# Gated cross-attention followed by a quantised gated feed-forward layer

A Trainium2 kernel in raw Bass, and a series of changes to it. Each change is traced through the code, then its result is given.

Five engine programs run side by side and are ordered only by counting semaphores. The first phase normalises `x` and projects the queries in four groups of four batches. The second phase streams the 16 context batches through three `ct` buffers, forming `v_all` and the split keys in `k_all`. Attention, which starts before that phase ends, loads queries and keys into four `qs`/`ks` slots, with slot 3 laid over the finished context tiles. In it PE forms scores, DVE takes row maxima, SP stores the turned maxima back as extra rows of `qs`, and ACT evaluates the exponentials. Meanwhile Pool quantises the feed-forward weights, which a last loop over 13 token tiles uses.

## The inputs

The reference program's inputs, by name, type and shape:

~~~text
x: float32 [16, 100, 512]
ctx_2048: float32 [16, 361, 512]
mask_BxS2_bf1: bool [16, 361]
g_xattn: float32 [1]
g_ffn: float32 [1]
L0_xattn_Wq: float32 [512, 512]
L0_xattn_Wk: float32 [512, 128]
L0_xattn_Wv: float32 [512, 128]
L0_xattn_Wo: float32 [512, 512]
L0_ffn_w_gate: float32 [2048, 512]
L0_ffn_w_up: float32 [2048, 512]
L0_ffn_w_down: float32 [512, 2048]
L0_ffn_ln_weight: float32 [2048]
~~~

## The kernel

This version passes the check below. Parts that the changes do not touch are left out, as marked.

~~~python
from contextlib import ExitStack
import concourse.bass as bass
from concourse import mybir
F32 = mybir.dt.float32
F32R = mybir.dt.float32r
BF16 = mybir.dt.bfloat16
U8 = mybir.dt.uint8
U16 = mybir.dt.uint16
ALU = mybir.AluOpType
ACT = mybir.ActivationFunctionType
AX_X = mybir.AxisListType.X
P = 128
B, SQ, D = 16, 100, 512
SK = 361
SKP = SK + 1
CT_BUFS = 3
G, HPG, DH = 4, 4, 32
H = G * HPG
HQ = HPG * SQ
C = D // P
CTW = C * SK + 1
F = 2048
FC = F // P
NJ = F // 512
T = B * SQ
NT, TAIL = T // P, T % P
KT = 121
KT_AT = [0, 120, 240]
KT_USED = [120, 120, 121]
UNITS = len(KT_AT) * G
PAIRS = H // 2
ROWS_S = 3 * DH + 5
ROWS = ROWS_S + 2
XG = 4
WCH = 3 * C
QCH = 1024
QN = WCH * F // QCH
MASKED = float(2 ** 100)
ROUND = float(1.5 * 2 ** 23)
MIDDLE = 2 ** 14
LN_EPS, Q_EPS, RMS_EPS = 1e-5, 1e-5, 1e-6
ABS_EARLY = 4
ABS_AT = {0: 2, 1: 3, 2: 4, 4: 5, 6: 6, 8: 7, 10: 8, 11: 9, 13: 10, 14: 11}
SCORES_AT = {8 + i: (i // 4, 2 * (i % 4)) for i in range(8)}
QK_STEPS = {5: 0, 9: 1, 13: 2}
SLOTS = 4
LATE_SLOT = 3
STEPS = B + 2
STORED_K = 2 * SKP * 4
QUANT_BYTES = QCH * 2
NORMALISE_BEHIND = {3: (0, 1), 5: (2,)}
BEHIND = {0: [("t", 2, 4), ("t", 2, 5), ("pv", 2, 0), ("turn", 1, 0), ("t", 2, 6), ("t", 2, 7)],
          1: [("t", 2, 8)],
          2: [("t", 2, 9), ("t", 2, 10)],
          3: [("t", 2, 11), ("pv", 2, 1)],
          4: [("t", 1, 0)],
          5: [("t", 1, 1), ("t", 1, 2), ("pv", 2, 2)],
          6: [("t", 1, 3)],
          7: []}
def flamingo_block(nc, x, ctx_t, mask, gates, wq, wk, wv, wo, w_ffn, ln_w, alibi_q, alibi_k, eye, out):
    base = (nc.sbuf_base + 31) // 32 * 32
    place = [base]
    def at(offset, name, shape, dt):
        return nc.alloc_sbuf_tensor_at(name, shape, dt, offset=offset)
    def size(shape, dt):
        n = 2 if dt == BF16 else 4
        for s in shape[1:]:
            n *= s
        return (n + 31) // 32 * 32
    def new(name, shape, dt):
        t = at(place[0], name, shape, dt)
        place[0] += size(shape, dt)
        return t
    def over(start, *specs):
        got = []
        for name, shape, dt in specs:
            got.append(at(start, name, shape, dt))
            start += size(shape, dt)
        return got, start
# ... lines 80 to 83 left out
    r_w = place[0]
    w_q = new("w_q", [P, WCH, F], BF16)
    r_o = place[0]
    o_t = new("o_t", [P, HPG, T], F32)
    r_v = place[0]
    v_all = new("v_all", [KT, B, 3 * P], F32)
    r_c = place[0]
    ct = [new(f"ct{i}", [P, CTW], F32) for i in range(CT_BUFS)]
    cth0 = new("cth0", [P, CTW], F32R)
    ctl0 = new("ctl0", [P, CTW], F32R)
# ... lines 94 to 99 left out
    r_a = place[0]
    (qs_late, ks_late), r_wo = over(r_c, ("qs_late", [ROWS, G, HQ], F32R), ("ks_late", [ROWS, G, SKP], F32R))
    qs = [qs_late if i == LATE_SLOT else new(f"qs{i}", [ROWS, G, HQ], F32R) for i in range(SLOTS)]
    ks = [ks_late if i == LATE_SLOT else new(f"ks{i}", [ROWS, G, SKP], F32R) for i in range(SLOTS)]
    r_p = place[0]
    p_t = new("p_t", [KT, UNITS, HQ], F32)
# ... lines 106 to 154 left out
    def cols(n):
        used[0] += n
        assert used[0] <= small.shape[1]
        return small[:, used[0] - n:used[0]]
# ... lines 159 to 174 left out
    q_scratch = nc.dram_tensor("q_scratch", [B, 2, P, HQ], F32, kind="Internal").ap()
    m_scratch = nc.dram_tensor("m_scratch", [B, SK], F32, kind="Internal").ap()
# ... lines 177 to 179 left out
    with ctx:
        def psum(name, shape):
            return ctx.enter_context(nc.psum_tensor(name, shape, F32))
        def sem(name):
            return ctx.enter_context(nc.semaphore(name))
# ... lines 185 to 240 left out
        def pairs_loop(eng, first, count, step):
            with eng.Fori(0, count // 2) as i:
                for j in range(2):
                    step(i * 2 + (first + j), (first + j) % 2, i + (first + j) // 2)
        def abs_buffer(n):
            return n % 2 if n < ABS_EARLY else 2 + n % 2
        def abs_count(n):
            return (n if n < ABS_EARLY else n - ABS_EARLY) // 2 + 1
        def qk_count(b):
            return 96 * (b // SLOTS + 1) + (32 if b % SLOTS == LATE_SLOT else 0)
        def ffn_steps(eng, step):
            for t in range(3):
                step(t, t % 2, t // 2)
            pairs_loop(eng, 3, 6, step)
            for t, rows in ((9, (P, P, P)), (10, (P, P, TAIL)), (11, (P, TAIL, 0)), (12, (TAIL, 0, 0))):
                step(t, t % 2, t // 2, *rows)
        block = ctx.enter_context(nc.Block())
        @block.sync
        def _(sp):
            def load_x(s):
                if s >= 2:
                    sp.wait_ge(xt_done, (s - 1) * C)
                sp.dma_start(xt[s % 2][:, :, :], x[s * XG:(s + 1) * XG].rearrange("b q d -> q b d")).then_inc(x_in[s % 2], 16)
            for k in range(XG):
                sp.dma_start(xt[0][:, k, :], x[k]).then_inc(x_first[k], 16)
            for dst, src in ((ident[:, :], eye), (gate_in, gates.rearrange("(a n) -> a n", a=1).broadcast_to([P, 2])),
                             (aq_f[96:101, :, :], alibi_q), (ak_f[96:103, :, :], alibi_k), (mask_u[:, :], mask)):
                sp.dma_start(dst, src).then_inc(const_in, 16)
            sp.dma_start(wq_f[:, :, :], wq).then_inc(wq_in, 16)
# ... lines 270 to 277 left out
            def store_q(s):
                sp.wait_ge(qh_ready, (s + 1) * HPG)
                sp.wait_ge(ql_ready, (s + 1) * HPG)
                for k in range(XG):
                    sp.dma_start(q_scratch[s * XG + k].rearrange("t p n -> p t n"),
                                 qhl[s % 2][:, k, :, :].bitcast(F32)).then_inc(q_stored[s % 2], 16)
            def load_ct(b):
                if b >= CT_BUFS:
                    sp.wait_ge(v_done, b - CT_BUFS + 1)
                    sp.wait_ge(ctl_ready, b - CT_BUFS + 1)
                sp.dma_start(ct[b % CT_BUFS][:, 0:C * SK], ctx_t[b].rearrange("(p c) s -> p (c s)", p=P)).then_inc(ct_in[b % CT_BUFS], 16)
            for s in range(B // XG):
                store_q(s)
                if s == 0:
                    sp.wait_ge(pads_set, 1)
                if s < CT_BUFS:
                    load_ct(s)
            def load_qk(b):
                slot = b % SLOTS
                q, n = q_scratch[b:b + 1], "o t (d g) n -> (o t d) g n"
                for rows, src in ((qs[slot][0:2 * DH], q), (qs[slot][2 * DH:3 * DH], q[:, 0:1])):
                    sp.dma_start(rows.bitcast(F32), src.rearrange(n, g=G)).then_inc(qk_in[slot], 16)
                for third, part in enumerate((0, 0, 1)):
                    sp.dma_start(ks[slot][DH * third:DH * (third + 1)].bitcast(F32),
                                 k_all[:, b, part, :].bitcast(F32)).then_inc(qk_in[slot], 16)
                sp.dma_start(ks[slot][100:101, :, 0:SK].bitcast(F32),
                             m_scratch[b:b + 1].rearrange("(o g) n -> o g n", g=1).broadcast_to([1, G, SK])).then_inc(qk_in[slot], 16)
            for b in range(B):
                if b + CT_BUFS < B:
                    load_ct(b + CT_BUFS)
                if b in QK_STEPS:
                    i = QK_STEPS[b]
                    if i == 0:
                        sp.wait_ge(mask_stored, 16)
                        sp.wait_ge(alibi_set, 6)
                        for k in range(2):
                            sp.wait_ge(q_stored[k], 16 * (B // 2))
                    sp.wait_ge(kl_ready, i + 1)
                    load_qk(i)
            def store_max(b):
                sp.wait_ge(nm_ready, b + 1)
                for part in range(2):
                    sp.dma_start(qs[b % SLOTS][ROWS_S + part:ROWS_S + part + 1, :, :].bitcast(F32).rearrange("p g (h q) -> p (g h) q", h=HPG),
                                 nm_t[H * part:H * part + H, :].bitcast(F32)).then_inc(nm_in, 16)
            def attention_step(b):
                if b == 1:
                    store_max(0)
                    sp.wait_ge(kl_ready, B)
                    store_max(1)
                    for to, start in ((qs_late[96:101], qs[0][96:101]), (ks_late[96:103], ks[0][96:103])):
                        sp.dma_start(to.bitcast(F32), start.bitcast(F32)).then_inc(qk_in[LATE_SLOT], 16)
                    sp.wait_ge(qk_in[LATE_SLOT], 32)
                    load_qk(LATE_SLOT)
                elif b > 2:
                    store_max(b - 1)
                if 2 <= b < B - 2:
                    sp.wait_ge(st_done, (b - 1) * UNITS)
                    load_qk(b + 2)
                if b == 8:
                    sp.dma_start(wo_f[:, :, :], wo).then_inc(wo_in, 16)
            def load_xb(t, par, rows=P):
                if not (isinstance(t, int) and t < 2):
                    sp.wait_ge(x1_ready, t - 1)
                sp.dma_start(xb[par][0:rows, :], x_rows[bass.ds(t * P, rows)]).then_inc(xb_in[par], 16)
            for b in range(1, B + 1):
                attention_step(b)
                if b == 14:
                    sp.wait_ge(pv_done, 36)
                    load_xb(0, 0)
                    load_xb(1, 1)
            sp.wait_ge(quant_done, QN)
            sp.dma_start(lnw[:, :], ln_w.rearrange("(a n) -> a n", a=1).broadcast_to([P, F])).then_inc(lnw_in, 16)
            def store_out(t, par, rows=P):
                sp.wait_ge(out_ready, t + 1)
                sp.dma_start(out_rows[bass.ds(t * P, rows)], ob[par][0:rows, :]).then_inc(out_stored[par], 16)
            def ffn_step(t, par, turn):
                load_xb(t + 2, par)
                store_out(t, par)
# ... lines 356 to 363 left out
        def _(pool):
            def passed():
                pool.sem_inc(pool_passed, 1)
            def x_rstd(s, par, turn):
                pool.wait_ge(mv_done, (s + 1) * XG)
                passed()
                nc.gpsimd.tensor_scalar(var_eps[par][0:SQ, :], mv[par][0:SQ, 1:2 * XG:2], LN_EPS, None, ALU.add).then_inc(var_set, 1)
                pool.wait_ge(var_set, s + 1)
                nc.gpsimd.tensor_tensor(rstd[par][0:SQ, :], var_eps[par][0:SQ, :],
                                        minus_half[0:SQ, :].broadcast_to([SQ, XG]), ALU.pow).then_inc(rstd_set, 1)
            def constant_rows(i):
                pool.wait_ge(const_in, 80)
                pool.wait_ge(rstd_set, i + 2)
                nc.gpsimd.tensor_copy(qs[i][96:101, :, :], aq_f[96:101, :, :]).then_inc(alibi_set, 1)
                nc.gpsimd.tensor_copy(ks[i][96:103, :, :], ak_f[96:103, :, :]).then_inc(alibi_set, 1)
                pool.wait_ge(alibi_set, 2 * i + 2)
            pool.wait_ge(consts_set, 1)
            for s in range(B // XG):
                x_rstd(s, s % 2, s // 2)
                if s > 0:
                    constant_rows(s - 1)
            pool.wait_ge(alibi_set, 6)
            pool.wait_ge(v_done, B - 2)
            def load_quant(n):
                nc.gpsimd.dma_start(quant_in[n % 2][:, :], w_ffn[n // 2, :, n % 2 * QCH:(n % 2 + 1) * QCH]).then_inc(quant_loaded[n % 2], 16)
            def quantise(n):
                buf = quant_in[n % 2][:, :]
                pool.wait_ge(quant_loaded[n % 2], (n // 2 + 1) * 16)
                nc.gpsimd.tensor_scalar(buf, buf, w_scale[:, n // 8:n // 8 + 1], ROUND, ALU.mult, ALU.add).then_inc(quant_step, 1)
                pool.wait_ge(quant_step, n * 2 + 1)
                nc.gpsimd.tensor_scalar(buf, buf, ROUND + 1.0, ROUND - 1.0, ALU.min, ALU.max).then_inc(quant_step, 1)
                pool.wait_ge(quant_step, n * 2 + 2)
                b = min((QUANT_BYTES * (n + 1) - 1) // STORED_K, B - 1)
                pool.wait_ge(qk_in[b % SLOTS], qk_count(b))
                nc.gpsimd.tensor_scalar(w_q[:, n // 2, n % 2 * QCH:(n % 2 + 1) * QCH], buf, -ROUND, 1.0, ALU.add, ALU.mult).then_inc(quant_done, 1)
                if n + 2 < QN:
                    pool.wait_ge(quant_done, n + 1)
                    load_quant(n + 2)
            load_quant(0)
            load_quant(1)
            pool.wait_ge(w_scale_set, 1)
            for n in range(QN):
                quantise(n)
            def ln_rstd(t, rows=P):
                pool.wait_ge(ln_step, t * 2 + 2)
                passed()
                nc.gpsimd.tensor_scalar(f_ve[0:rows], f_mv[0:rows, 1:2], LN_EPS, None, ALU.add).then_inc(f_rstd_set, 1)
                pool.wait_ge(f_rstd_set, t * 2 + 1)
                nc.gpsimd.tensor_tensor(f_rstd[0:rows], f_ve[0:rows], minus_half[0:rows], ALU.pow).then_inc(f_rstd_set, 1)
            def o_low(t, rows=P):
                pool.wait_ge(oh_ready, t + 1)
                nc.gpsimd.tensor_tensor(ol[:, :, 0:rows], o_t[:, :, bass.ds(t * P, rows)], oh[:, :, 0:rows].bitcast(F32),
                                        ALU.subtract).then_inc(ol_ready, 1)
            def weigh(t, par, blocks, rows=P):
                for j in blocks:
                    if j == 0 and not (isinstance(t, int) and t < 2):
                        pool.wait_ge(y_turned, (t - 1) * 2)
                    pool.wait_ge(h_done, t * NJ + (j + 1))
                    c = slice(512 * j, 512 * j + 512)
                    nc.gpsimd.tensor_tensor(z[par][0:rows, c], h[0:rows, c], lnw[0:rows, c], ALU.mult).then_inc(z_done, 1)
            def rms(t, rows=P):
                pool.wait_ge(rms_sum_set, t + 1)
                passed()
                nc.gpsimd.tensor_scalar(f_var[0:rows], f_cc[0:rows], RMS_EPS, None, ALU.add).then_inc(rms_var_set, 1)
                pool.wait_ge(rms_var_set, t + 1)
                nc.gpsimd.tensor_tensor(f_r[0:rows], f_var[0:rows], minus_half[0:rows], ALU.pow).then_inc(rms_set, 1)
            def keep_x1(t, par, turn, rows=P):
                pool.wait_ge(x1_ready, t + 1)
                if not (isinstance(t, int) and t < 2):
                    pool.wait_ge(out_stored[par], turn * 16)
                passed()
                nc.gpsimd.tensor_copy(ob[par][0:rows, :], x1[par][0:rows, :]).then_inc(x1_kept, 1)
# ... lines 436 to 446 left out
            o_low(1)
            pool.wait_ge(lnw_in, 16)
            ffn_steps(pool, ffn_step)
        @block.scalar
        def _(act):
            def copy_high(dst, src, scale=1.0):
                return nc.scalar.activation(dst, src, ACT.Identity, scale=scale)
            def x_high(s):
                for c in range(C):
                    act.wait_ge(xt_done, s * C + (c + 1))
                    if c == 0 and s > 1:
                        act.wait_ge(q_done, (s - 1) * HPG)
                    copy_high(xh[s % 2][:, c, :], bank[c][:, 0:HQ]).then_inc(xh_ready, 1)
            def load_abs(n):
                if n >= 2 and n not in (ABS_EARLY, ABS_EARLY + 1):
                    act.wait_ge(abs_done, n - 1)
                if n in (ABS_EARLY, ABS_EARLY + 1):
                    act.wait_ge(q_stored[n % 2], 16 * (B // 2))
                buf = abs_buffer(n)
                act.dma_start(abs_bufs[buf][:, :], w_ffn[n]).then_inc(abs_loaded[buf], 16)
            def sum_abs(n):
                buf = abs_buffer(n)
                act.wait_ge(abs_loaded[buf], 16 * abs_count(n))
                nc.scalar.activation(abs_bufs[buf][:, :], abs_bufs[buf][:, :], ACT.Abs,
                                     accum_out=w_abs[:, n:n + 1]).then_inc(abs_done, 1)
            def q_high(s, heads):
                for h in heads:
                    act.wait_ge(q_done, s * HPG + (h + 1))
                    if h == 0 and s > 1:
                        act.wait_ge(q_stored[s % 2], 16 * XG * (s // 2))
                    copy_high(qhl[s % 2][:, :, 0, h * SQ:(h + 1) * SQ], bank4[h][:, 0:HQ].rearrange("p (b q) -> p b q", b=XG),
                              scale=float(DH) ** -0.5).then_inc(qh_ready, 1)
            def split_ctx(b):
                act.wait_ge(ct_in[b % CT_BUFS], 16 * (b // CT_BUFS + 1))
                if b >= 2:
                    act.wait_ge(k_done, b - 1)
                copy_high(cth[b % 2][:, :], ct[b % CT_BUFS][:, :]).then_inc(cth_ready, 1)
            act.wait_ge(wq_in, 16)
            copy_high(wq_h[:, :, :], wq_f[:, :, :]).then_inc(wq_high, 1)
            x_high(0)
            act.wait_ge(wkv_in, 32 * C)
            copy_high(wk_h[:, :, :], wk_f[:, :, :]).then_inc(wk_high, 1)
            act.wait_ge(const_in, 80)
            nc.scalar.activation(gate_t, gate_in, ACT.Tanh).then_inc(gate_done, 1)
            load_abs(0)
            load_abs(1)
            for s in range(B // XG):
                q_high(s, (0, 1))
                if s + 1 < B // XG:
                    x_high(s + 1)
                q_high(s, (2, 3))
                if 0 < s < 3:
                    sum_abs(s - 1)
                    load_abs(s + 1)
                if s == 2:
                    nc.scalar.preload_act_table_set("natural_log_exp_and_others")
                    act.wait_ge(pads_set, 1)
                    split_ctx(0)
            def ctx_step(b):
                if ABS_EARLY < ABS_AT.get(b, WCH) + 1 < WCH:
                    load_abs(ABS_AT[b] + 1)
                if b + 1 < B:
                    split_ctx(b + 1)
                act.wait_ge(v_done, b + 1)
                copy_high(v_all[:, b, :], bank[2 + b % 2][0:KT, 0:3 * P]).then_inc(v_ready, 1)
                act.wait_ge(k_done, b + 1)
                copy_high(k_all[:, b, 0, :], bank[b % 2][:, 0:SKP]).then_inc(kh_ready, 1)
                if b in ABS_AT:
                    sum_abs(ABS_AT[b])
            load_abs(ABS_EARLY)
            def exps(b, *units):
                for j in units:
                    act.wait_ge(st_done, b * UNITS + (j + 1))
                    if j % G == 0 and b > 0:
                        act.wait_ge(pv_done, b * 3 - (2 - j // G))
                    nc.scalar.activation(p_t[:, j, :], bank[j % 2][0:KT, 0:HQ], ACT.Exp).then_inc(exp_done, 1)
            def turned_max(b):
                act.wait_ge(nm_turned, b + 1)
                if b > 0:
                    act.wait_ge(nm_in, b * 32)
                copy_high(nm_t[:, :], wide[1][0:2 * H, 0, 400:400 + SQ]).then_inc(nm_ready, 1)
            def keep_pv(b):
                act.wait_ge(pv_done, b * 3 + 3)
                if b > 0:
                    act.wait_ge(newton_step, b * 2 - 1)
                nc.scalar.activation(sum_kept[:, :], bank[3][:, 0:HQ], ACT.Identity).then_inc(o_copied, 1)
                nc.scalar.activation(o_t[:, :, b * SQ:(b + 1) * SQ], bank[2][:, 0:HQ].rearrange("p (h q) -> p h q", h=HPG),
                                     ACT.Identity).then_inc(o_copied, 1)
            def log_sums(b):
                act.wait_ge(o_copied, b * 2 + 1)
                if not (isinstance(b, int) and b == 0):
                    act.wait_ge(o_ready, b)
                nc.scalar.activation(log_sum[:, :], sum_kept[:, :], ACT.Ln).then_inc(log_ready, 1)
            def inverse_sums(b):
                act.wait_ge(log_ready, b + 1)
                nc.scalar.activation(inv_sum[:, :], log_sum[:, :], ACT.Exp, scale=-1.0).then_inc(inv_ready, 1)
            def o_high(t, rows=P):
                if isinstance(t, int) and t < 2:
                    act.wait_ge(o_ready, 2 if t == 0 else B)
                if not (isinstance(t, int) and t == 0):
                    act.wait_ge(wo_done, t)
                copy_high(oh[:, :, 0:rows], o_t[:, :, bass.ds(t * P, rows)]).then_inc(oh_ready, 1)
            def xq_round(t, rows=P):
                act.wait_ge(scales_ready, t + 1)
                if not (isinstance(t, int) and t == 0):
                    act.wait_ge(xq_turned, t)
                nc.scalar.activation(xq_f[0:rows, :], xd[0:rows, :], ACT.Identity, bias=round_mid[0:rows],
                                     scale=f_s[0:rows]).then_inc(xq_rounded, 1)
            def xq_out(t, rows=P):
                act.wait_ge(xq_turned, t + 1)
                turned = (wide[1][:, 0, :] if isinstance(t, int) and t == 0 else bank[2][:, :]).bitcast(U16)
                nc.scalar.activation(xq[:, :, 0:rows], turned[:, 0:C * P].rearrange("p (c n) -> p c n", c=C)[:, :, 0:rows],
                                     ACT.Identity, bias=minus_mid).then_inc(xq_ready, 1)
            def attention_step(b):
                if b >= 2:
                    exps(b - 2, 4, 5)
                if b >= 3:
                    log_sums(b - 3)
                    inverse_sums(b - 3)
                if 2 <= b <= B:
                    turned_max(b - 1)
                if b == B + 1:
                    xq_round(0)
                if b >= 2:
                    exps(b - 2, 6, 7)
                if b == B + 1:
                    xq_out(0)
                if b >= 2:
                    exps(b - 2, 8, 9, 10, 11)
                if b <= B:
                    exps(b - 1, 0, 1, 2)
                if b >= 2:
                    keep_pv(b - 2)
                if b <= B:
                    exps(b - 1, 3)
            for b in range(B):
                ctx_step(b)
                if b == 12:
                    turned_max(0)
            for b in range(1, STEPS):
                attention_step(b)
                if b == 9:
                    act.wait_ge(wo_in, 16)
                    copy_high(wo_h[:, :, :], wo_f[:, :, :]).then_inc(wo_high, 1)
                if b == B - 2:
                    act.wait_ge(wo_low, 1)
                    o_high(0)
            log_sums(B - 1)
            inverse_sums(B - 1)
            def silu(t, par, j, rows=P):
                if j == 0:
                    act.wait_ge(c_ready, t * 3 + 1)
                act.wait_ge(gu_done, t * NJ + (j + 1))
                if not (isinstance(t, int) and t == 0 and j < 2):
                    act.wait_ge(h_done, t * NJ + (j - 1))
                nc.scalar.activation(silu_g[j % 2][0:rows, :], wide[j % 2][0:rows, 0, :], ACT.Silu,
                                     scale=f_cg[par][0:rows]).then_inc(silu_done, 1)
# ... lines 604 to 611 left out
            def y_round(t, par, rows=P):
                act.wait_ge(qs_ready, t + 1)
                for n in range(2):
                    half = z[par][0:rows, F // 2 * n:F // 2 * (n + 1)]
                    nc.scalar.activation(half, half, ACT.Identity, bias=round_mid[0:rows],
                                         scale=f_qs[par][0:rows]).then_inc(y_ready, 1)
            def yq_out(t, n, rows=P):
                act.wait_ge(y_turned, t * 2 + (n + 1))
                if n == 0 and not (isinstance(t, int) and t == 0):
                    act.wait_ge(down_done, t)
                nc.scalar.activation(yq[:, 8 * n:8 * n + 8, 0:rows],
                                     bank[2 + n][:, :].bitcast(U16).rearrange("p (c n) -> p c n", c=8)[:, :, 0:rows],
                                     ACT.Identity, bias=minus_mid).then_inc(yq_ready, 1)
            o_high(1)
            nc.scalar.preload_act_table_set("silu_and_others")
            def ffn_step(t, par, turn, rows=P, ahead=P, ahead2=P):
                behind = not (isinstance(t, int) and t == 0)
# ... lines 629 to 651 left out
        def _(dve):
# ... lines 653 to 657 left out
            nc.vector.memset(ones_keys[:, :], 1.0).then_inc(consts_set, 1)
            nc.vector.memset(ct[0][:, C * SK:CTW], 0.0)
            nc.vector.memset(ct[1][:, C * SK:CTW], 0.0)
            nc.vector.memset(ct[2][:, C * SK:CTW], 0.0).then_inc(pads_set, 1)
            def stats_x(s, par):
                if s > 0:
                    dve.wait_ge(x_in[par], 16 * ((s + 1) // 2))
                for k in range(XG):
                    if s == 0:
                        dve.wait_ge(x_first[k], 16)
                    nc.vector.bn_stats(bn6[par][0:SQ, 6 * k:6 * k + 6], xt[par][:, k, :]).then_inc(bn_done, 1)
                for k in range(XG):
                    dve.wait_ge(bn_done, XG * s + k + 1)
                    nc.vector.bn_aggr(mv[par][0:SQ, 2 * k:2 * k + 2], bn6[par][0:SQ, 6 * k:6 * k + 6]).then_inc(mv_done, 1)
            def norm_x(s, par):
                dve.wait_ge(rstd_set, s + 1)
                for k in range(XG):
                    nc.vector.tensor_scalar(xt[par][:, k, :], xt[par][:, k, :], mv[par][0:SQ, 2 * k:2 * k + 1],
                                            rstd[par][0:SQ, k:k + 1], ALU.subtract, ALU.mult).then_inc(xn_ready, 1)
            def x_low(s):
                for c in range(C):
                    dve.wait_ge(xh_ready, s * C + c + 1)
                    nc.vector.tensor_tensor(xl[s % 2][:, c, :], bank[c][:, 0:HQ], xh[s % 2][:, c, :].bitcast(F32), ALU.subtract).then_inc(xl_ready, 1)
            def q_low(s, heads):
                for h in heads:
                    dve.wait_ge(qh_ready, s * HPG + h + 1)
                    nc.vector.scalar_tensor_tensor(
                        out=qhl[s % 2][:, :, 1, h * SQ:(h + 1) * SQ], in0=bank4[h][:, 0:HQ].rearrange("p (b q) -> p b q", b=XG),
                        scalar=float(DH) ** -0.5, in1=qhl[s % 2][:, :, 0, h * SQ:(h + 1) * SQ].bitcast(F32),
                        op0=ALU.mult, op1=ALU.subtract).then_inc(ql_ready, 1)
            def ctx_low(b):
                dve.wait_ge(cth_ready, b + 1)
                nc.vector.tensor_tensor(ctl[b % 2][:, :], ct[b % CT_BUFS][:, :], cth[b % 2][:, :].bitcast(F32), ALU.subtract).then_inc(ctl_ready, 1)
            stats_x(0, 0)
            norm_x(0, 0)
            dve.wait_ge(wq_high, 1)
            nc.vector.tensor_tensor(wq_l[:, :, :], wq_f[:, :, :], wq_h[:, :, :].bitcast(F32), ALU.subtract).then_inc(wq_low, 1)
            x_low(0)
            stats_x(1, 1)
            norm_x(1, 1)
            dve.wait_ge(const_in, 80)
            nc.vector.tensor_scalar(mask_r[:, :], mask_u[:, :], -1.0, MASKED, ALU.add, ALU.mult).then_inc(mask_set, 1)
            dve.wait_ge(wk_high, 1)
            nc.vector.tensor_tensor(wk_l[:, :, :], wk_f[:, :, :], wk_h[:, :, :].bitcast(F32), ALU.subtract).then_inc(wk_low, 1)
            for s in range(B // XG):
                q_low(s, (0, 1))
                if s + 1 < B // XG:
                    x_low(s + 1)
                if s + 2 < B // XG:
                    stats_x(s + 2, s % 2)
                q_low(s, (2, 3))
                if s + 2 < B // XG:
                    norm_x(s + 2, s % 2)
                if s == 2:
                    ctx_low(0)
            def ctx_step(b):
                if b + 1 < B:
                    ctx_low(b + 1)
                dve.wait_ge(kh_ready, b + 1)
                nc.vector.tensor_tensor(k_all[:, b, 1, :], bank[b % 2][:, 0:SKP], k_all[:, b, 0, :].bitcast(F32), ALU.subtract).then_inc(kl_ready, 1)
            def weight_sums():
                dve.wait_ge(abs_done, WCH)
                nc.vector.tensor_reduce(w_sum, w_abs.rearrange("p (m c) -> p m c", m=3), AX_X, ALU.add).then_inc(wstat, 1)
            def weight_scales():
                dve.wait_ge(w_total, 1)
                nc.vector.tensor_scalar(w_mean, wide[1][:, 1, 400:403], 1.0 / (D * F), Q_EPS, ALU.mult, ALU.max).then_inc(wstat, 1)
                dve.wait_ge(wstat, 2)
                nc.vector.reciprocal(w_scale, w_mean).then_inc(w_scale_set, 1)
                nc.vector.tensor_scalar(w_g, w_mean[:, 0:1], 1.0 / 127.0, None, ALU.mult).then_inc(wstat, 1)
                nc.vector.tensor_scalar(w_u, w_mean[:, 1:2], 1.0 / 127.0, None, ALU.mult).then_inc(wstat, 1)
                dve.wait_ge(gate_done, 1)
                nc.vector.tensor_scalar(w_dg, w_mean[:, 2:3], gate_t[:, 1:2], 1.0 / 127.0, ALU.mult, ALU.mult).then_inc(wstat, 1)
            def largest_scores(b, u):
                dve.wait_ge(s_done, b * PAIRS + (u + 1))
                nc.vector.tensor_reduce(row_max[b % 2][:, 2 * u:2 * u + 2], wide[u % 2][0:SQ, :, 0:SK], AX_X, ALU.max).then_inc(s_maxed, 1)
            def split_max(b):
                dve.wait_ge(s_maxed, b * PAIRS + PAIRS)
                if b > 0:
                    dve.wait_ge(nm_turned, b)
                nc.vector.tensor_scalar(nm_q[:, 0:H], row_max[b % 2][:, :], -1.0, None, ALU.mult).then_inc(nm_split, 1)
                dve.wait_ge(nm_split, b * 2 + 1)
                nc.vector.scalar_tensor_tensor(out=nm_q[:, H:2 * H], in0=row_max[b % 2][:, :], scalar=-1.0,
                                               in1=nm_q[:, 0:H].bitcast(F32), op0=ALU.mult, op1=ALU.subtract).then_inc(nm_split, 1)
            def normalise(b, step):
                if step == 0:
                    dve.wait_ge(inv_ready, b + 1)
                    nc.vector.tensor_tensor(log_sum[:, :], sum_kept[:, :], inv_sum[:, :], ALU.mult).then_inc(newton_step, 1)
                elif step == 1:
                    dve.wait_ge(newton_step, b * 2 + 1)
                    nc.vector.scalar_tensor_tensor(out=log_sum[:, :], in0=log_sum[:, :], scalar=2.0, in1=inv_sum[:, :],
                                                   op0=ALU.subtract, op1=ALU.mult).then_inc(newton_step, 1)
                else:
                    dve.wait_ge(newton_step, b * 2 + 2)
                    o = o_t[:, :, bass.ds(b * SQ, SQ)]
                    nc.vector.scalar_tensor_tensor(out=o, in0=o, scalar=-1.0, in1=log_sum[:, :].rearrange("p (h q) -> p h q", h=HPG),
                                                   op0=ALU.mult, op1=ALU.mult).then_inc(o_ready, 1)
            for b in range(B):
                ctx_step(b)
                if b in SCORES_AT:
                    old, first = SCORES_AT[b]
                    for u in range(first, first + 2):
                        largest_scores(old, u)
                if b == 11:
                    split_max(0)
            split_max(1)
            weight_sums()
            weight_scales()
            for b in range(2, B):
                for u in range(PAIRS):
                    largest_scores(b, u)
                    if b >= 3:
                        for step in NORMALISE_BEHIND.get(u, ()):
                            normalise(b - 3, step)
                split_max(b)
                if b == 10:
                    dve.wait_ge(wo_high, 1)
                    nc.vector.tensor_tensor(wo_l[:, :, :], wo_f[:, :, :], wo_h[:, :, :].bitcast(F32), ALU.subtract).then_inc(wo_low, 1)
            def residual(t, par, turn, rows=P):
                r = slice(0, rows)
                dve.wait_ge(wo_done, t + 1)
                dve.wait_ge(xb_in[par], turn * 16 + 16)
                if not (isinstance(t, int) and t < 2):
                    dve.wait_ge(x1_kept, t - 1)
                product = wide[0][:, 0, :] if isinstance(t, int) and t == 0 else bank[0][:, :]
                nc.vector.scalar_tensor_tensor(out=x1[par][r, :], in0=product[r, :], scalar=gate_t[r, 0:1], in1=xb[par][r, :],
                                               op0=ALU.mult, op1=ALU.add).then_inc(x1_ready, 1)
            def x1_stats(t, par, rows=P):
                dve.wait_ge(x1_ready, t + 1)
                nc.vector.bn_stats(f_bn[0:rows], x1[par][0:rows, :]).then_inc(ln_step, 1)
            def x1_mean_var(t, rows=P):
                dve.wait_ge(ln_step, t * 2 + 1)
                dve.sem_inc(dve_passed, 1)
                nc.vector.bn_aggr(f_mv[0:rows], f_bn[0:rows]).then_inc(ln_step, 1)
            def center(t, par, rows=P):
                r = slice(0, rows)
                dve.wait_ge(ln_step, t * 2 + 2)
                if not (isinstance(t, int) and t == 0):
                    dve.wait_ge(xq_rounded, t)
                nc.vector.tensor_scalar(xd[r, :], x1[par][r, :], f_mv[r, 0:1], None, ALU.subtract).then_inc(xd_ready, 1)
            def xd_largest(t, rows=P):
                r = slice(0, rows)
                dve.wait_ge(xd_ready, t + 1)
                nc.vector.tensor_reduce(f_am[r], xd[r, :], AX_X, ALU.max, apply_absolute_value=True).then_inc(scale_step, 1)
# ... lines 801 to 810 left out
            def h_factors(t, par, rows=P):
                r = slice(0, rows)
                nc.vector.tensor_scalar(f_c[par][r], f_amc[r], w_u[r], None, ALU.mult).then_inc(c_ready, 1)
                dve.wait_ge(c_ready, t * 3 + 2)
                nc.vector.tensor_scalar(f_c2[par][r], f_c[par][r], f_c[par][r], 1.0 / F, ALU.mult, ALU.mult).then_inc(c_ready, 1)
            def by_up(t, j, rows=P):
                r = slice(0, rows)
                dve.wait_ge(silu_done, t * NJ + (j + 1))
                if j == 0 and not (isinstance(t, int) and t == 0):
                    dve.wait_ge(z_done, t * NJ)
                    dve.wait_ge(sq_done, t * 2)
                nc.vector.tensor_tensor(h[r, 512 * j:512 * j + 512], silu_g[j % 2][r, :], wide[j % 2][r, 1, :], ALU.mult).then_inc(h_done, 1)
            def largest(t, par, n, rows=P):
                r = slice(0, rows)
                dve.wait_ge(z_done, t * NJ + 2 * (n + 1))
                nc.vector.tensor_reduce(f_zmax[r, n:n + 1], z[par][r, F // 2 * n:F // 2 * (n + 1)], AX_X, ALU.max,
                                        apply_absolute_value=True).then_inc(zmax_done, 1)
# ... lines 828 to 846 left out
            def second_sublayer(t, par, rows=P):
                r = slice(0, rows)
                dve.wait_ge(down_done, t + 1)
                dve.wait_ge(x1_kept, t + 1)
                nc.vector.scalar_tensor_tensor(out=ob[par][r, :], in0=bank[1][r, :], scalar=f_dq[par][r], in1=ob[par][r, :],
                                               op0=ALU.mult, op1=ALU.add).then_inc(out_ready, 1)
# ... lines 853 to 887 left out
        def _(pe):
# ... lines 889 to 905 left out
            def project_q(s, heads):
# ... lines 907 to 909 left out
                for h in heads:
                    if s > 0:
                        pe.wait_ge(ql_ready, HPG * (s - 1) + h + 1)
                    cs = slice(h * P, (h + 1) * P)
                    three_pass(bank4[h][:, 0:HQ], [((wq_h[:, c, cs], wq_l[:, c, cs]), (xh[s % 2][:, c, :], xl[s % 2][:, c, :]))
                                                   for c in range(C)]).then_inc(q_done, 1)
            pe.wait_ge(const_in, 80)
            turn_x(0)
# ... lines 918 to 922 left out
            def ctx_step(b):
                tile = ct[b % CT_BUFS]
                pe.wait_ge(ct_in[b % CT_BUFS], 16 * (b // CT_BUFS + 1))
                if b >= 2:
                    pe.wait_ge(v_ready, b - 1)
                for kt, k0 in enumerate(KT_AT):
                    for c in range(C):
                        mm = nc.tensor.matmul(bank[2 + b % 2][0:KT, kt * P:(kt + 1) * P], tile[:, c * SK + k0:c * SK + k0 + KT],
                                              wv_f[:, c, :], start=(c == 0), stop=(c == C - 1))
                mm.then_inc(v_done, 1)
                pe.wait_ge(ctl_ready, b + 1)
                if b >= 2:
                    pe.wait_ge(kl_ready, b - 1)
                three_pass(bank[b % 2][:, 0:SKP], [((wk_h[:, c, :], wk_l[:, c, :]),
                                                    (cth[b % 2][:, c * SK:c * SK + SKP], ctl[b % 2][:, c * SK:c * SK + SKP]))
                                                   for c in range(C)]).then_inc(k_done, 1)
            def weight_totals():
                pe.wait_ge(wstat, 1)
                pe.wait_ge(s_maxed, 2 * PAIRS)
                nc.tensor.matmul(wide[1][:, 1, 400:403], ones_all[:, :], w_sum, start=True, stop=True).then_inc(w_total, 1)
            def scores(b, u):
                if u == 0:
                    pe.wait_ge(qk_in[b % SLOTS], qk_count(b))
                if b == 2 and u == 1:
                    pe.wait_ge(w_scale_set, 1)
                if b > 0 or u > 1:
                    pe.wait_ge(s_maxed, b * PAIRS + (u - 1))
# ... lines 950 to 956 left out
            def scores_t(b, j):
                kt, g = divmod(j, G)
                if j == 0:
                    pe.wait_ge(nm_in, b * 32 + 32)
                    if b == 0:
                        pe.wait_ge(v_ready, B)
                        pe.wait_ge(kl_ready, B)
                if b > 0 or j > 1:
                    pe.wait_ge(exp_done, b * UNITS + (j - 1))
# ... lines 966 to 979 left out
            def turn_maxima(b):
                pe.wait_ge(nm_split, b * 2 + 2)
                nc.tensor.transpose(wide[1][0:2 * H, 0, 400:400 + SQ], nm_q[:, :].bitcast(F32), ident[0:SQ, 0:SQ]).then_inc(nm_turned, 1)
# ... lines 983 to 992 left out
            pe.wait_ge(wk_low, 1)
            pe.wait_ge(pads_set, 1)
            for b in range(B):
                ctx_step(b)
# ... lines 997 to 1010 left out
            def attention_out(t, rows=P):
# ... lines 1012 to 1018 left out
                three_pass(dst[0:rows, :], [((oh[:, h, 0:rows], ol[:, h, 0:rows]), (wo_h[:, h, :], wo_l[:, h, :]))
                                                for h in range(HPG)]).then_inc(wo_done, 1)
            def turn_xq(t, rows=P):
                pe.wait_ge(xq_rounded, t + 1)
# ... lines 1023 to 1105 left out
    def high(a):
        return (a.view(np.uint32) & np.uint32(0xFFFFF000)).view(np.float32)
# ... lines 1108 to 1116 left out
def kernel(x, ctx_2048, mask_BxS2_bf1, g_xattn, g_ffn, L0_xattn_Wq, L0_xattn_Wk, L0_xattn_Wv, L0_xattn_Wo,
# ... lines 1118 to 1122 left out
    def by_chunk(w):
        return np.asarray(w).reshape(-1, P, w.shape[-1]).transpose(1, 0, 2)
# ... lines 1125 to 1140 left out
    args = {name: nc.dram_tensor(name, a.shape, mybir.dt.from_np(a.dtype), kind="ExternalInput").ap()
            for name, a in given.items()}
    out = nc.dram_tensor("out", (B, SQ, D), F32, kind="ExternalOutput").ap()
# ... lines 1144 to 1147 left out
~~~

## The check

Each version is built for the chip and then run in the instruction-level simulator with its race detector on. The run must end, and the outputs must be finite and agree with the reference within bounds. A version can fail by a data race (a PSUM bank conflict among them), a semaphore race, a deadlock, NaN or inf, wrong values, a read of memory that it has not written, or a refusal by the build. The simulator fills memory that was never written with NaN and refuses most reads of bytes that still belong to an earlier tile.

## Change 1, to the kernel above

~~~diff
--- before.py
+++ after.py
@@ -320,20 +320,17 @@
                     sp.dma_start(qs[b % SLOTS][ROWS_S + part:ROWS_S + part + 1, :, :].bitcast(F32).rearrange("p g (h q) -> p (g h) q", h=HPG),
                                  nm_t[H * part:H * part + H, :].bitcast(F32)).then_inc(nm_in, 16)
             def attention_step(b):
+                store_max(b - 1)
                 if b == 1:
-                    store_max(0)
                     sp.wait_ge(kl_ready, B)
-                    store_max(1)
                     for to, start in ((qs_late[96:101], qs[0][96:101]), (ks_late[96:103], ks[0][96:103])):
                         sp.dma_start(to.bitcast(F32), start.bitcast(F32)).then_inc(qk_in[LATE_SLOT], 16)
                     sp.wait_ge(qk_in[LATE_SLOT], 32)
                     load_qk(LATE_SLOT)
-                elif b > 2:
-                    store_max(b - 1)
-                if 2 <= b < B - 2:
+                elif b < B - 2:
                     sp.wait_ge(st_done, (b - 1) * UNITS)
                     load_qk(b + 2)
-                if b == 8:
+                if b == 2:
                     sp.dma_start(wo_f[:, :, :], wo).then_inc(wo_in, 16)
             def load_xb(t, par, rows=P):
                 if not (isinstance(t, int) and t < 2):
@@ -685,9 +682,10 @@
                         out=qhl[s % 2][:, :, 1, h * SQ:(h + 1) * SQ], in0=bank4[h][:, 0:HQ].rearrange("p (b q) -> p b q", b=XG),
                         scalar=float(DH) ** -0.5, in1=qhl[s % 2][:, :, 0, h * SQ:(h + 1) * SQ].bitcast(F32),
                         op0=ALU.mult, op1=ALU.subtract).then_inc(ql_ready, 1)
-            def ctx_low(b):
-                dve.wait_ge(cth_ready, b + 1)
-                nc.vector.tensor_tensor(ctl[b % 2][:, :], ct[b % CT_BUFS][:, :], cth[b % 2][:, :].bitcast(F32), ALU.subtract).then_inc(ctl_ready, 1)
+            def constant_rows():
+                for i in (0, 1, 2):
+                    nc.vector.tensor_copy(qs[i][96:101, :, :], aq_f[96:101, :, :]).then_inc(alibi_set, 1)
+                    nc.vector.tensor_copy(ks[i][96:103, :, :], ak_f[96:103, :, :]).then_inc(alibi_set, 1)
             stats_x(0, 0)
             norm_x(0, 0)
             dve.wait_ge(wq_high, 1)
@@ -708,8 +706,9 @@
                 q_low(s, (2, 3))
                 if s + 2 < B // XG:
                     norm_x(s + 2, s % 2)
-                if s == 2:
-                    ctx_low(0)
+            def ctx_low(b):
+                dve.wait_ge(cth_ready, b + 1)
+                nc.vector.tensor_tensor(ctl[b % 2][:, :], ct[b % CT_BUFS][:, :], cth[b % 2][:, :].bitcast(F32), ALU.subtract).then_inc(ctl_ready, 1)
             def ctx_step(b):
                 if b + 1 < B:
                     ctx_low(b + 1)
~~~

The change begins each sync attention step with `store_max(b - 1)`, loads `wo_f` at step 2, defines a vector-side `constant_rows`, and moves `ctx_low` below the projection loop without its `ctx_low(0)` call. Two things are to be checked: whether `store_max(1)` may follow the late-slot load, and whether `ctl[0]` is written for batch 0 and `ctl_ready` reaches every count waited for.

`store_max(1)` waits for `nm_ready` 2 and writes rows 101 and 102 of `qs[1]`. The late-slot block writes slot 3 and copies constant rows out of slot 0. They share no byte, step 2 brings `nm_in` to 64, and `scores_t(1, 0)` waits for 1 * 32 + 32 = 64. This order holds.

The remaining call on DVE is `ctx_low(b + 1)` inside `ctx_step`, so batches 1 to 15 get a low part and batch 0 gets none. In `ctx_step(0)` ACT issues `split_ctx(1)`, `cth_ready` reaches 2, and `ctx_low(1)` fills `ctl[1]` and raises `ctl_ready` to 1. PE's `ctx_step(0)` waits `pe.wait_ge(ctl_ready, b + 1)`, which is 1, and that count lets it pass. Its `three_pass` then takes `ctl[b % 2]`, the tile `ctl0`, which no instruction has written.

The count is also one short: 15 increments against the wait for 16 at batch 15. That stall lies fifteen batches later, so the unwritten read is met first.

Verdict: it reads memory that it has not written, or goes out of bounds.

Result: the version read memory that it had not written, or went out of bounds.

~~~text
RuntimeError: Attempt to read data for sbuf tensor ctl0_60 (id: 17) accessed memory that's uninitialized
~~~

## Change 2, to the kernel above

~~~diff
--- before.py
+++ after.py
@@ -320,20 +320,17 @@
                     sp.dma_start(qs[b % SLOTS][ROWS_S + part:ROWS_S + part + 1, :, :].bitcast(F32).rearrange("p g (h q) -> p (g h) q", h=HPG),
                                  nm_t[H * part:H * part + H, :].bitcast(F32)).then_inc(nm_in, 16)
             def attention_step(b):
+                store_max(b - 1)
                 if b == 1:
-                    store_max(0)
                     sp.wait_ge(kl_ready, B)
-                    store_max(1)
                     for to, start in ((qs_late[96:101], qs[0][96:101]), (ks_late[96:103], ks[0][96:103])):
                         sp.dma_start(to.bitcast(F32), start.bitcast(F32)).then_inc(qk_in[LATE_SLOT], 16)
                     sp.wait_ge(qk_in[LATE_SLOT], 32)
                     load_qk(LATE_SLOT)
-                elif b > 2:
-                    store_max(b - 1)
-                if 2 <= b < B - 2:
+                elif b < B - 2:
                     sp.wait_ge(st_done, (b - 1) * UNITS)
                     load_qk(b + 2)
-                if b == 8:
+                if b == 2:
                     sp.dma_start(wo_f[:, :, :], wo).then_inc(wo_in, 16)
             def load_xb(t, par, rows=P):
                 if not (isinstance(t, int) and t < 2):
~~~

The change makes every sync attention step begin with `store_max(b - 1)`, so that `store_max(1)` follows the late-slot load, and issues the `wo_f` load at step 2 rather than step 8. Two things are to be checked: whether `nm_in` still reaches each count that `scores_t` and `turned_max` wait for, and whether the bytes under `wo_f` are free by step 2.

`store_max` issues two copies, 32 counts on `nm_in`, so after step b the total is 32 * b. `scores_t(b, 0)` waits for `b * 32 + 32`, which `store_max(b)` at step b + 1 completes. `turned_max(1)` waits for `nm_in` 32 before overwriting `nm_t`. Step 1 supplies that, and the copy raises `nm_ready` to 2 for step 2. Between the two stores SP waits only for `kl_ready` 16 and for 32 on `qk_in[LATE_SLOT]`. The first is work of the context loop and the second is SP's own copies, so neither needs `store_max(1)`.

`r_wo`, by its name the start of `wo_f`, lies 6400 + 5792 = 12192 bytes past `r_c`, after `ks_late` and among the tiles `ct[2]`, `cth0` and `ctl0`. Before step 2 SP has passed `sp.wait_ge(kl_ready, B)`. DVE's sixteenth increment follows `kh_ready` 16, and ACT's copy behind that waited for `v_done` 16 and `k_done` 16, the final reads of the context tiles. The load therefore meets no live owner, and ACT's wait for `wo_in` after its step 9 is fed from step 2.

Verdict: it passes the check.

Result: the version passed the check.

## Change 3, on top of change 2

This one passes the check and is taken as given; a later change starts from it.

~~~diff
--- before.py
+++ after.py
@@ -40,9 +40,9 @@
 MIDDLE = 2 ** 14
 LN_EPS, Q_EPS, RMS_EPS = 1e-5, 1e-5, 1e-6
 ABS_EARLY = 4
-ABS_AT = {0: 2, 1: 3, 2: 4, 4: 5, 6: 6, 8: 7, 10: 8, 11: 9, 13: 10, 14: 11}
+ABS_AT = {1: 4, 3: 5, 5: 6, 7: 7, 9: 8, 11: 9, 13: 10, 14: 11}
 SCORES_AT = {8 + i: (i // 4, 2 * (i % 4)) for i in range(8)}
-QK_STEPS = {5: 0, 9: 1, 13: 2}
+QK_STEPS = {4: 0, 6: 1, 9: 2}
 SLOTS = 4
 LATE_SLOT = 3
 STEPS = B + 2
@@ -377,10 +377,9 @@
             pool.wait_ge(consts_set, 1)
             for s in range(B // XG):
                 x_rstd(s, s % 2, s // 2)
-                if s > 0:
-                    constant_rows(s - 1)
             pool.wait_ge(alibi_set, 6)
-            pool.wait_ge(v_done, B - 2)
+            pool.wait_ge(w_scale_set, 1)
+            pool.wait_ge(q_done, B // XG * HPG)
             def load_quant(n):
                 nc.gpsimd.dma_start(quant_in[n % 2][:, :], w_ffn[n // 2, :, n % 2 * QCH:(n % 2 + 1) * QCH]).then_inc(quant_loaded[n % 2], 16)
             def quantise(n):
@@ -398,7 +397,6 @@
                     load_quant(n + 2)
             load_quant(0)
             load_quant(1)
-            pool.wait_ge(w_scale_set, 1)
             for n in range(QN):
                 quantise(n)
             def ln_rstd(t, rows=P):
@@ -473,11 +471,6 @@
                         act.wait_ge(q_stored[s % 2], 16 * XG * (s // 2))
                     copy_high(qhl[s % 2][:, :, 0, h * SQ:(h + 1) * SQ], bank4[h][:, 0:HQ].rearrange("p (b q) -> p b q", b=XG),
                               scale=float(DH) ** -0.5).then_inc(qh_ready, 1)
-            def split_ctx(b):
-                act.wait_ge(ct_in[b % CT_BUFS], 16 * (b // CT_BUFS + 1))
-                if b >= 2:
-                    act.wait_ge(k_done, b - 1)
-                copy_high(cth[b % 2][:, :], ct[b % CT_BUFS][:, :]).then_inc(cth_ready, 1)
             act.wait_ge(wq_in, 16)
             copy_high(wq_h[:, :, :], wq_f[:, :, :]).then_inc(wq_high, 1)
             x_high(0)
@@ -492,15 +485,18 @@
                 if s + 1 < B // XG:
                     x_high(s + 1)
                 q_high(s, (2, 3))
-                if 0 < s < 3:
+                if s > 0:
                     sum_abs(s - 1)
-                    load_abs(s + 1)
-                if s == 2:
-                    nc.scalar.preload_act_table_set("natural_log_exp_and_others")
-                    act.wait_ge(pads_set, 1)
-                    split_ctx(0)
+                    if s + 1 < ABS_EARLY:
+                        load_abs(s + 1)
+            sum_abs(ABS_EARLY - 1)
+            def split_ctx(b):
+                act.wait_ge(ct_in[b % CT_BUFS], 16 * (b // CT_BUFS + 1))
+                if b >= 2:
+                    act.wait_ge(k_done, b - 1)
+                copy_high(cth[b % 2][:, :], ct[b % CT_BUFS][:, :]).then_inc(cth_ready, 1)
             def ctx_step(b):
-                if ABS_EARLY < ABS_AT.get(b, WCH) + 1 < WCH:
+                if b in ABS_AT and ABS_AT[b] + 1 < WCH:
                     load_abs(ABS_AT[b] + 1)
                 if b + 1 < B:
                     split_ctx(b + 1)
@@ -510,7 +506,11 @@
                 copy_high(k_all[:, b, 0, :], bank[b % 2][:, 0:SKP]).then_inc(kh_ready, 1)
                 if b in ABS_AT:
                     sum_abs(ABS_AT[b])
+            nc.scalar.preload_act_table_set("natural_log_exp_and_others")
+            act.wait_ge(pads_set, 1)
             load_abs(ABS_EARLY)
+            split_ctx(0)
+            act.wait_ge(q_done, B // XG * HPG)
             def exps(b, *units):
                 for j in units:
                     act.wait_ge(st_done, b * UNITS + (j + 1))
@@ -582,7 +582,7 @@
                     turned_max(0)
             for b in range(1, STEPS):
                 attention_step(b)
-                if b == 9:
+                if b == 4:
                     act.wait_ge(wo_in, 16)
                     copy_high(wo_h[:, :, :], wo_f[:, :, :]).then_inc(wo_high, 1)
                 if b == B - 2:
@@ -682,9 +682,10 @@
                         out=qhl[s % 2][:, :, 1, h * SQ:(h + 1) * SQ], in0=bank4[h][:, 0:HQ].rearrange("p (b q) -> p b q", b=XG),
                         scalar=float(DH) ** -0.5, in1=qhl[s % 2][:, :, 0, h * SQ:(h + 1) * SQ].bitcast(F32),
                         op0=ALU.mult, op1=ALU.subtract).then_inc(ql_ready, 1)
-            def ctx_low(b):
-                dve.wait_ge(cth_ready, b + 1)
-                nc.vector.tensor_tensor(ctl[b % 2][:, :], ct[b % CT_BUFS][:, :], cth[b % 2][:, :].bitcast(F32), ALU.subtract).then_inc(ctl_ready, 1)
+            def constant_rows():
+                for i in (0, 1, 2):
+                    nc.vector.tensor_copy(qs[i][96:101, :, :], aq_f[96:101, :, :]).then_inc(alibi_set, 1)
+                    nc.vector.tensor_copy(ks[i][96:103, :, :], ak_f[96:103, :, :]).then_inc(alibi_set, 1)
             stats_x(0, 0)
             norm_x(0, 0)
             dve.wait_ge(wq_high, 1)
@@ -705,8 +706,9 @@
                 q_low(s, (2, 3))
                 if s + 2 < B // XG:
                     norm_x(s + 2, s % 2)
-                if s == 2:
-                    ctx_low(0)
+            def ctx_low(b):
+                dve.wait_ge(cth_ready, b + 1)
+                nc.vector.tensor_tensor(ctl[b % 2][:, :], ct[b % CT_BUFS][:, :], cth[b % 2][:, :].bitcast(F32), ALU.subtract).then_inc(ctl_ready, 1)
             def ctx_step(b):
                 if b + 1 < B:
                     ctx_low(b + 1)
@@ -748,8 +750,11 @@
                     o = o_t[:, :, bass.ds(b * SQ, SQ)]
                     nc.vector.scalar_tensor_tensor(out=o, in0=o, scalar=-1.0, in1=log_sum[:, :].rearrange("p (h q) -> p h q", h=HPG),
                                                    op0=ALU.mult, op1=ALU.mult).then_inc(o_ready, 1)
+            ctx_low(0)
             for b in range(B):
                 ctx_step(b)
+                if b == 1:
+                    constant_rows()
                 if b in SCORES_AT:
                     old, first = SCORES_AT[b]
                     for u in range(first, first + 2):
@@ -766,7 +771,7 @@
                         for step in NORMALISE_BEHIND.get(u, ()):
                             normalise(b - 3, step)
                 split_max(b)
-                if b == 10:
+                if b == 5:
                     dve.wait_ge(wo_high, 1)
                     nc.vector.tensor_tensor(wo_l[:, :, :], wo_f[:, :, :], wo_h[:, :, :].bitcast(F32), ALU.subtract).then_inc(wo_low, 1)
             def residual(t, par, turn, rows=P):
~~~

## Change 4, to the kernel above

~~~diff
--- before.py
+++ after.py
@@ -40,9 +40,9 @@
 MIDDLE = 2 ** 14
 LN_EPS, Q_EPS, RMS_EPS = 1e-5, 1e-5, 1e-6
 ABS_EARLY = 4
-ABS_AT = {0: 2, 1: 3, 2: 4, 4: 5, 6: 6, 8: 7, 10: 8, 11: 9, 13: 10, 14: 11}
+ABS_AT = {1: 4, 3: 5, 5: 6, 7: 7, 9: 8, 11: 9, 13: 10, 14: 11}
 SCORES_AT = {8 + i: (i // 4, 2 * (i % 4)) for i in range(8)}
-QK_STEPS = {5: 0, 9: 1, 13: 2}
+QK_STEPS = {4: 0, 6: 1, 9: 2}
 SLOTS = 4
 LATE_SLOT = 3
 STEPS = B + 2
~~~

The change replaces the `ABS_AT` table with one whose entries cover 4 to 11, and moves the three `QK_STEPS` entries to steps 4, 6 and 9. Two things are to be checked: whether the bytes of `qs` and `ks` are free at the new `load_qk` steps, and whether `sum_abs` runs for every `n` so that `abs_done` reaches the counts in `load_abs` and `weight_sums`.

`load_qk(0)` at step 4 stands behind `alibi_set` 6, both `q_stored` counts at 128 and `kl_ready` 1. In the same step it also stands behind `load_ct(7)`, which waits for `ctl_ready` 5. No `load_qk` write into `qs` or `ks` precedes these.

Ahead of the context loop `if 0 < s < 3:` gives `sum_abs(0)` and `sum_abs(1)`; chunks 2 and 3 are loaded there and left to `ABS_AT`. The new table begins at 4, so `sum_abs(4)` in `ctx_step(1)` is the third increment of `abs_done`. In `ctx_step(3)`, `load_abs(6)` waits `act.wait_ge(abs_done, n - 1)`, which is 5. Only ACT raises that count, and it parks at 3.

ACT parks before `split_ctx(4)`, so `cth_ready` stays 4. DVE's `ctx_low(4)` wants 5, which holds `ctl_ready` at 4. PE's key product for batch 4 and SP's `load_ct(7)` want 5, and Pool wants `v_done` 14. Nobody can move. `weight_sums` would also wait for 12 against 2 + 8 = 10 sums, but it comes after the loop.

Verdict: it deadlocks.

Result: the version deadlocked.

~~~text
DeadlockException: Deadlock detected!
simulate(): machine quiescent with 17 timeline(s) still parked — deadlock:
  core 0 I-1124: parked on SemWait { wait: SyncWait { sync_type: semaphore, id: 141, ant_name: Some("abs_done"), wait_mode: sem_ge_imm, wait_value: Some(5), wait_reg: None }, receive_overhead_ns: 4 }
  core 0 I-198: parked on SemWait { wait: SyncWait { sync_type: semaphore, id: 153, ant_name: Some("ctl_ready"), wait_mode: sem_ge_imm, wait_value: Some(5), wait_reg: None }, receive_overhead_ns: 0 }
  core 0 I-2419: parked on SemWait { wait: SyncWait { sync_type: semaphore, id: 152, ant_name: Some("cth_ready"), wait_mode: sem_ge_imm, wait_value: Some(5), wait_reg: None }, receive_overhead_ns: 7 }
[cut]
~~~

## Change 5, on top of change 3

~~~diff
--- before.py
+++ after.py
@@ -40,9 +40,9 @@
 MIDDLE = 2 ** 14
 LN_EPS, Q_EPS, RMS_EPS = 1e-5, 1e-5, 1e-6
 ABS_EARLY = 4
-ABS_AT = {1: 4, 3: 5, 5: 6, 7: 7, 9: 8, 11: 9, 13: 10, 14: 11}
+ABS_AT = {0: 2, 1: 3, 2: 4, 4: 5, 6: 6, 8: 7, 10: 8, 11: 9, 13: 10, 14: 11}
 SCORES_AT = {8 + i: (i // 4, 2 * (i % 4)) for i in range(8)}
-QK_STEPS = {4: 0, 6: 1, 9: 2}
+QK_STEPS = {5: 0, 9: 1, 13: 2}
 SLOTS = 4
 LATE_SLOT = 3
 STEPS = B + 2
@@ -377,9 +377,10 @@
             pool.wait_ge(consts_set, 1)
             for s in range(B // XG):
                 x_rstd(s, s % 2, s // 2)
+                if s > 0:
+                    constant_rows(s - 1)
             pool.wait_ge(alibi_set, 6)
-            pool.wait_ge(w_scale_set, 1)
-            pool.wait_ge(q_done, B // XG * HPG)
+            pool.wait_ge(v_done, B - 2)
             def load_quant(n):
                 nc.gpsimd.dma_start(quant_in[n % 2][:, :], w_ffn[n // 2, :, n % 2 * QCH:(n % 2 + 1) * QCH]).then_inc(quant_loaded[n % 2], 16)
             def quantise(n):
@@ -397,6 +398,7 @@
                     load_quant(n + 2)
             load_quant(0)
             load_quant(1)
+            pool.wait_ge(w_scale_set, 1)
             for n in range(QN):
                 quantise(n)
             def ln_rstd(t, rows=P):
@@ -471,6 +473,11 @@
                         act.wait_ge(q_stored[s % 2], 16 * XG * (s // 2))
                     copy_high(qhl[s % 2][:, :, 0, h * SQ:(h + 1) * SQ], bank4[h][:, 0:HQ].rearrange("p (b q) -> p b q", b=XG),
                               scale=float(DH) ** -0.5).then_inc(qh_ready, 1)
+            def split_ctx(b):
+                act.wait_ge(ct_in[b % CT_BUFS], 16 * (b // CT_BUFS + 1))
+                if b >= 2:
+                    act.wait_ge(k_done, b - 1)
+                copy_high(cth[b % 2][:, :], ct[b % CT_BUFS][:, :]).then_inc(cth_ready, 1)
             act.wait_ge(wq_in, 16)
             copy_high(wq_h[:, :, :], wq_f[:, :, :]).then_inc(wq_high, 1)
             x_high(0)
~~~

The change restores the former `ABS_AT` and `QK_STEPS` tables, the gpsimd `constant_rows` calls and the `v_done` wait before `load_quant`, and adds an earlier definition of `split_ctx`. Two things are to be checked: whether `alibi_set` at 6 covers every write of the constant rows into `qs` and `ks`, and whether each `abs_loaded` wait in `sum_abs` covers every load issued into that buffer.

Pool again makes six constant-row copies, and DVE's `constant_rows()` after `ctx_step(1)` makes six more into the same rows. SP's wait for 6 cannot cover twelve, and no DVE wait covers Pool's copies into `qs[2]` and `ks[2]`. That is one fault, but DVE reaches it only after `kh_ready` 2, which ACT's `ctx_step(1)` raises.

In the version it starts from, ACT runs `sum_abs` for 0 to 3 ahead of the context loop, and its test `if b in ABS_AT and ABS_AT[b] + 1 < WCH:` has no lower bound. With `ABS_AT[0]` back at 2, `ctx_step(0)` issues `load_abs(3)` a second time. It waits for `abs_done` 2, met by `sum_abs(0)` and `sum_abs(1)`, and writes buffer 1.

`sum_abs(3)`, the fourth increment, rewrites `abs_bufs[1]` in place. ACT's waits in between are on `pads_set`, `q_stored[0]`, `ct_in[0]` and `q_done`, none of which counts it. The two writes are unordered, and `abs_loaded[1]` heads for 48 against waits of 32. This load precedes ACT's `ctx_step(1)`, so it is met first.

Verdict: it fails with a data race.

Result: the version failed with a data race.

~~~text
RaceCondition: Single-core race (core 0)
WRITE(abs_a1_83) without proper synchronization with prior op WRITE(abs_a1_83) which is Activation instruction #43, but this WRITE is only synchronized with Activation instructions through #36. The current op is SDMA packets on HWDGE queue of Activation (qActDynamicHW) engines 0,1,2,3,4,5,6,7,8,9,10,11,12,13,14,15 (#5 on engine 0).
Prior Instruction I-1096 : ACT Activation wait:S[abs_loaded1]>=32 out=[dt.float32@abs_a1_83_set:[[2048, 128], [1, 2048]], dt.float32@small_50_set+91:[[224, 128], [1, 1]]] in=[dt.float32@abs_a1_83_set:[[2048, 128], [1, 2048]], 0, 1, 0] func=ActivationFunctionType.Abs  update:S[abs_done]++1
[cut]
~~~
